# A change to a kernel

A Trainium2 kernel in raw Bass. Each change is traced through the code before it is run; then its result is given, and at the end why.

## The inputs

The reference program's inputs, by name, type and shape:

~~~text
L0_attn_hidden_states: float32 [4, 1024, 128]
L0_attn_Wq: float32 [128, 128]
L0_attn_bq: float32 [128]
L0_attn_Wk: float32 [8, 128]
L0_attn_Wv: float32 [8, 128]
L0_attn_bv: float32 [8]
L0_attn_Wo: float32 [128, 128]
L0_attn_bo: float32 [128]
L0_ffn_w_gate: int32 [384, 128]
L0_ffn_w_up: int32 [384, 128]
L0_ffn_w_down: int32 [128, 384]
L1_attn_Wq: float32 [128, 128]
L1_attn_bq: float32 [128]
L1_attn_Wk: float32 [128, 128]
L1_attn_bk: float32 [128]
L1_attn_Wv: float32 [128, 128]
L1_attn_bv: float32 [128]
L1_attn_Wo: float32 [128, 128]
L1_attn_bo: float32 [128]
L1_attn_beta: float32 [1]
L1_ffn_w_gate: int32 [384, 128]
L1_ffn_w_up: int32 [384, 128]
L1_ffn_w_down: int32 [128, 384]
~~~

## The kernel

This version passes the check below. Parts that the changes do not touch are left out, as marked.

~~~python
import numpy as np
import concourse.bass as bass
from concourse import mybir
from contextlib import ExitStack
F32 = mybir.dt.float32
BF16 = mybir.dt.bfloat16
I32 = mybir.dt.int32
ACT = mybir.ActivationFunctionType
ALU = mybir.AluOpType
AX = mybir.AxisListType
ds = bass.ds
B, T, D = 4, 1024, 128
P = 128
H0, HD = 16, 8
HID = 384
BLK = HID // P
NT = B * T // P
TPC = 4
CH = TPC * P
NC = B * T // CH
EPS = 1e-5
W_SCALE = float(np.float32(1.0 / 127.0))
Q_SCALE = HD ** -0.5
HG = 2
HPG = H0 // HG
PAIRS = B * HG
# ... lines 27 to 29 left out
A_STEPS = TPC * HPG
# ... lines 31 to 38 left out
def build(nc, x_in, wf_in, wi_in, vec_in, bo_in, out):
    ctx = ExitStack()
    with ctx:
        def sb(name, shape, dt=F32):
            return ctx.enter_context(nc.sbuf_tensor(name, shape, dt))
        def sem(name):
            return ctx.enter_context(nc.semaphore(name))
# ... lines 46 to 51 left out
        n_scr = nc.dram_tensor("n_scr", [PAIRS, P // HG, T], F32, kind="Internal").ap()
# ... lines 53 to 55 left out
        kf_rd = k_far.rearrange("i d (n t) -> i (d n) t", n=2)
        c_rd = c_scr.rearrange("i u (g r) t -> i u g r t", r=32)
        xres = sb("xres", [P, NT, D])
        xnT = sb("xnT", [P, B * T])
        wT = sb("wT", [P, NW, D])
# ... lines 61 to 67 stand in the diff
        bq0c, kvbc, bq1c, bk1c, bv1c = (cols[:, n:n + 1] for n in range(5))
        bq1s, bk1s, be = (cols[:, n:n + 1] for n in range(5, 8))
        q_bias, k_bias = cols[:, 8:9], cols[:, 9:10]
        nq_bias, nk_bias, nbe = (cols[:, n:n + 1] for n in range(10, 13))
        dq_b, dk_b = cols[:, 13:14], cols[:, 14:15]
        stats = sb("stats", [P, NT, 6])
        mv = sb("mv", [P, NT, 2])
        rstd = sb("rstd", [P, NT])
        vare = sb("vare", [P, NT])
        tmp32 = sb("tmp32", [P, NT])
        probs = sb("probs", [P, 2, 4, CH])
        xn = probs[:, :, :, :].rearrange("p a b n -> p (a b n)").rearrange("p (n d) -> p n d", d=D)
        v_st = sb("v_st", [P, 2, KT, 2, 32])
        qa = sb("qa", [P, 2, HPG, CH], BF16)
        ka = sb("ka", [P, 2, T], BF16)
        qb = sb("qb", [P, 2, HPG, CH], BF16)
        kb = sb("kb", [P, 2, T], BF16)
        negmax = sb("negmax", [P, 2, HPG, TPC])
        w_diff = sb("w_diff", [P, 2, D // 2])
        nm_turned = sb("nm_turned", [P, 2, HPG * TPC])
        nm_parts = sb("nm_parts", [P, 2, MROWS, HPG * TPC], BF16)
        ctx_raw = sb("ctx_raw", [P, 2, CH])
        sums = sb("sums", [P, 64])
        rsum = sb("rsum", [P, 64])
        arena = sb("arena", [P, ARENA])
# ... lines 93 to 101 left out
        qf = part(NC * CH).rearrange("p (c t) -> p c t", c=NC)
        nat_words = part(NW * D)
        int_words = part(18 * D)
        w_int = int_words.bitcast(I32).rearrange("p (n d) -> p n d", d=D)
        kvT, k_rest = part(T), part(T)
# ... lines 107 to 115 stand in the diff
        up0 = part(2 * CH).rearrange("p (s t) -> p s t", s=2)
        spare = carve(xnT, T)
        ctx_in, rec_in, ctx_n = (spare(T)[0:P // HG].rearrange("p (u t) -> p u t", u=2) for _ in range(3))
        part = carve(arena, 0)
        def two(n=1):
            return part(2 * n * CH).rearrange("p (s n t) -> p s n t", s=2, n=n)[:, :, 0 if n == 1 else slice(0, n), :]
        hid1, silu1, up1 = two(BLK), two(), two()
        (s_q, s_qn, s_k, s_kn, kv, kvn, c_kv, c_kvn, c_k, c_kn, p1, p2, p3, p4, attn) = (
            two() for _ in range(15))
        result = two().rearrange("p s (n d) -> p s n d", d=D)
        cn = qa[:].rearrange("p s h t -> p (s h t)").bitcast(F32)[:, 0:T]
        xn1 = qa[:].rearrange("p s h t -> p (s h t)").bitcast(F32)[:, T:2 * T].rearrange("p (n d) -> p n d", d=D)
        x1 = part(T).rearrange("p (n d) -> p n d", d=D)
        bt = 2 * TPC
        stats1, mv1 = stats[:, 0:bt, :], mv[:, 0:bt, :]
# ... lines 131 to 133 left out
        ps = ctx.enter_context(nc.psum_tensor("ps", [P, 8, CH], F32))
        ident_ready = sem("ident_ready")
        consts_ready = sem("consts_ready")
        x_loaded = [sem(f"x_loaded{n}") for n in range(NC)]
# ... lines 138 to 140 left out
        bo_loaded = sem("bo_loaded")
        kb_ones = sem("kb_ones")
        w_cast = sem("w_cast")
        wdiff_ready = sem("wdiff_ready")
        bq_scaled = sem("bq_scaled")
        bn_step = sem("bn_step")
# ... lines 147 to 152 stand in the diff
        kvT_ready = [sem(f"kvT_ready{n}") for n in range(2)]
        k_split = [sem(f"k_split{n}") for n in range(2)]
        k_stored = [sem(f"k_stored{n}") for n in range(HG)]
        v_turned = sem("v_turned")
        v_ones = sem("v_ones")
        v_all_ready = sem("v_all_ready")
        q_proj = sem("q_proj")
        q_f32 = sem("q_f32")
        q_step = sem("q_step")
        q_stored = [[sem(f"q_stored{n}_{g}") for g in range(HG)] for n in range(2)]
# ... lines 163 to 188 left out
        x_added = [sem(f"x_added{n}") for n in range(2)]
# ... lines 190 to 211 left out
        def wait(eng, s, count):
            if not isinstance(count, int) or count > 0:
                eng.wait_ge(s, count)
# ... lines 215 to 226 left out
        def is_last(b):
            return isinstance(b, int) and b == B - 1
        def is_last_pair(i):
            return isinstance(i, int) and i == PAIRS - 1
# ... lines 231 to 237 stand in the diff
            for dst, q, run in ((total, s_q, runs[0]), (other, s_qn, runs[1])):
                op(dst[:, tc, :], q[:, tc, :], run[:, tc, :], ALU.mult).then_inc(s, 1)
            eng.wait_ge(s, n + 2)
            op(total[:, tc, :], total[:, tc, :], other[:, tc, :], ALU.add).then_inc(s, 1)
# ... lines 242 to 249 left out
        def split_q(eng, c, step):
            s = c % 2
            parts = q_parts[:, s, :, :]
            if step == 0:
                eng.wait_ge(q_f32, c + 1)
                for g in range(HG):
                    wait(eng, q_stored[s][g], 64 * (c // 2))
            wait(eng, q_step, 4 * c + step)
            if step in (0, 2):
                dst, src = parts[:, step // 2, :], (qf[:, c, :], q_rest[:, s, :])[step // 2]
                copy = nc.scalar.copy if c >= SPLIT_FROM else nc.vector.tensor_copy
                copy(dst, src).then_inc(q_step, 1)
            else:
                dst, src, part = ((q_rest[:, s, :], qf[:, c, :], parts[:, 0, :]),
                                  (parts[:, 2, :], q_rest[:, s, :], parts[:, 1, :]))[step // 2]
                subtract = nc.gpsimd.tensor_tensor if c >= SPLIT_FROM else nc.vector.tensor_tensor
                subtract(dst, src, part, ALU.subtract).then_inc(q_step, 1)
        def split_k(eng, n, step):
            src, parts, rest = ((kvT0, k_parts0, k_rest0), (kvT, k_parts, k_rest))[n]
            if step == 0:
                eng.wait_ge(kvT_ready[n], 2)
            wait(eng, k_split[n], step)
            if step in (0, 2):
                copy = (nc.vector.tensor_copy, nc.scalar.copy)[n]
                copy(parts[:, 1 + step // 2, :], (src, rest)[step // 2][:, :]).then_inc(k_split[n], 1)
            else:
                dst, a, b = ((rest[:, :], src[:, :], parts[:, 1, :]),
                             (parts[:, 0, :], rest[:, :], parts[:, 2, :]))[step // 2]
# ... lines 278 to 280 left out
        def _(sp):
            for c in range(NC):
                sp.dma_start(xres[:, c * TPC:(c + 1) * TPC, :],
                             x_in.rearrange("b t d -> (b t) d")[c * CH:(c + 1) * CH, :]
                             .rearrange("(n p) d -> p n d", p=P)).then_inc(x_loaded[c], 16)
            def store_k(b, g, stored):
                rows = k_parts[32 * b:32 * b + HD, :, :] if b else k_parts0[0:HD, :, :]
                near = rows[:, 1:3, :].rearrange("p n t -> p (n t)").unsqueeze(1).broadcast_to([HD, 2, 2 * T])
                sp.dma_start(k_near[HG * b + g, :, :, :], near).then_inc(stored, 16)
                sp.dma_start(k_far[HG * b + g, :, :], rows[:, 0:2, :].rearrange("p n t -> p (n t)")).then_inc(stored, 16)
            def store_q(c, g):
                b, tc = divmod(c, 2)
                rows = slice(HPG * HD * g, HPG * HD * (g + 1))
                sp.wait_ge(q_step, 4 * c + 4)
                u = 2 * (HG * b + g) + tc
                for scr, j, m in ((q_near, 0, 0), (q_near, 1, 1), (q_far, 0, 0), (q_far, 1, 2)):
                    dst = scr[:, j, u, :, :].rearrange("d h t -> h d t")
                    sp.dma_start(dst, q_parts[rows, tc, m, :]).then_inc(q_stored[tc][g], 16)
            def stacks(q_dst, k_dst, low, i, par):
                qn = qn_rd[:, ds(2 * i + par, 1), :].broadcast_to([2 * HD, 2, HPG * CH])
                qf = qf_rd[:, ds(2 * i + par, 1), :].squeeze(1)
                kn = kn_rd[ds(i, 1)].squeeze(0)
                kf = kf_rd[ds(i, 1)].squeeze(0)
                address(sp, qn, qf, kn, kf)
                near, far = slice(low, low + 4 * HD), slice(low + 4 * HD, low + PROWS)
                return [(q_dst[near, par, :, :].rearrange("p h t -> p (h t)"), qn),
                        (q_dst[far, par, :, :].rearrange("p h t -> p (h t)"), qf),
                        (k_dst[near, par, :], kn), (k_dst[far, par, :], kf)]
            def load_a(i, par):
                u = 2 * i + par
                moves = stacks(qa, ka, UP, i, par)
                wait(sp, a_scores, A_STEPS * (u - 1))
                for dst, src in moves:
                    sp.dma_start(dst, src).then_inc(a_in[par], 16)
# ... lines 315 to 332 left out
            def store_ctx(i, par):
# ... lines 334 to 336 left out
                sp.dma_start(dst, ctx_raw[:, par, :]).then_inc(ctx_stored[par], 16)
# ... lines 338 to 350 left out
            def load_ctx(p):
                moves = []
                for par in range(2):
                    for s in range(2):
                        rows = slice(32 * s, 32 * s + 32)
                        moves.append((ctx_in[rows, par, :], c_rd[ds(p, 1), par, :, 8 * s:8 * s + 8, :].squeeze(0)))
                        moves.append((rec_in[rows, par, :], r_scr[ds(p, 1), par, :, s, :].squeeze(0).unsqueeze(1)
                                      .broadcast_to([4, HD, CH])))
# ... lines 359 to 371 left out
            store_k(0, 0, k_stored[0])
            store_q(0, 0)
            sp.wait_ge(k_stored[0], 32)
            sp.wait_ge(kb_ones, 32)
# ... lines 376 to 388 stand in the diff
                load_v(0, par)
            sp.wait_ge(k_split[1], 4)
# ... lines 391 to 406 stand in the diff
                    sp.wait_ge(a_scores, A_STEPS * UNITS)
                sp.wait_ge(ctx_n_stored, 16 * min(2 * b + 2, PAIRS))
                wait(sp, proj_done, 2 * b)
                sp.dma_start(cn, src).then_inc(cn_loaded, 16)
            def during(i):
# ... lines 412 to 420 left out
                if not last:
                    load_a(i + 1, 1)
# ... lines 423 to 433 left out
                if not last2:
                    load_a(i + 2, 0)
# ... lines 436 to 440 left out
            def store(b, tc):
                dst = out[ds(b, 1), tc * CH:(tc + 1) * CH, :].squeeze(0).rearrange("(n p) d -> p n d", p=P)
                address(sp, dst)
                sp.wait_ge(x_added[1], 2 * b + tc + 1)
# ... lines 445 to 454 left out
                if b == 0:
                    load_cn(3)
                store(b, 1)
            for tc in range(2):
# ... lines 459 to 465 stand in the diff
        @block.gpsimd
        def _(pool):
            nc.gpsimd.memset(ident[:, :], 0.0).then_inc(ident_ready, 1)
            pool.wait_ge(ident_ready, 1)
            nc.gpsimd.affine_select(out=ident[:, :], in_=ident[:, :], compare_op=ALU.not_equal, fill=1.0,
# ... lines 471 to 475 left out
            for s in range(2):
                nc.gpsimd.memset(v_all[:, :, :, s, 16 + s:17 + s], 1.0).then_inc(v_ones, 1)
            pool.wait_ge(consts_ready, 2)
            own = ident[:, :].rearrange("p (h e) -> p h e", e=2)
# ... lines 480 to 491 stand in the diff
                    n = BLK * c + k
                    slot = (BLK * tc + k) % 2
# ... lines 494 to 513 stand in the diff
                add_y0(pool, c)
            def normalise(p):
# ... lines 516 to 523 stand in the diff
                    split_max(pool, nc.gpsimd, 2 * p + 2)
            def den_product(b, tc):
                c = 2 * b + tc
                pool.wait_ge(scans, 3 * c + 1)
                wait(pool, den_done, c - 1)
                nc.gpsimd.tensor_tensor(p3[:, tc, :], s_q[:, tc, :], c_k[:, tc, :],
                                        ALU.mult).then_inc(den_step, 1)
# ... lines 531 to 535 left out
            def bias_x1(b):
                pool.wait_ge(proj_added, 2 * b + 2)
                for n in range(2):
                    nc.gpsimd.tensor_tensor(xres[:, ds(bt * b + TPC * n, TPC), :], x1[:, TPC * n:TPC * n + TPC, :],
                                            bo_b[:, 1, :].unsqueeze(1).broadcast_to([P, TPC, D]),
                                            ALU.add).then_inc(x1_biased, 1)
# ... lines 542 to 555 left out
        def _(act):
# ... lines 557 to 559 left out
            act.dma_start(bo_b[:, :, :], bo_in.partition_broadcast(P)).then_inc(bo_loaded, 16)
            def silu_and_up(layer, n, at, act_g, up):
                slot = at % 2
                wait(act, h_ready[layer], n - 1)
                for r in range(2):
                    act.wait_ge(gu_done[layer], 2 * n + r + 1)
                    src = ps[:, gu_bank(layer, 2 * at + r), :]
                    if r == 0:
                        nc.scalar.activation(act_g[:, slot, :], src, ACT.Silu).then_inc(gu_taken[layer], 1)
                    else:
                        nc.scalar.copy(up[:, slot, :], src).then_inc(gu_taken[layer], 1)
# ... lines 571 to 576 stand in the diff
                    rows, dst = ((slice(0, 32), kvT0), (slice(0, P), kvT))[n]
                    nc.scalar.activation(dst[:, h * CH:(h + 1) * CH], ps[rows, h, :], ACT.Identity,
                                         bias=kvbc[rows, :]).then_inc(kvT_ready[n], 1)
            def take_q(c):
                act.wait_ge(q_proj, c + 1)
                nc.scalar.activation(qf[:, c, :], ps[:, q_bank(c), :], ACT.Identity, bias=bq0c,
                                     scale=Q_SCALE).then_inc(q_f32, 1)
            def take_y0(c):
                act.wait_ge(y_done[0], c + 1)
                wait(act, x_added[0], c - 1)
                nc.scalar.copy(y_sb[:, c % 2, :], ps[:, 7, :]).then_inc(y_taken, 1)
            for c in range(EARLY):
                take_xnT0(c)
# ... lines 590 to 611 stand in the diff
            take_y0(1)
            for c in range(SPLIT_FROM, NC):
                for k in range(BLK):
                    silu_and_up(0, BLK * c + k, (BLK * c + k) % (2 * BLK), silu0, up0)
                    if k == 0:
                        split_q(act, c, 0)
                split_q(act, c, 2)
                take_y0(c - 1)
            nc.scalar.activation(be, be, ACT.Exp).then_inc(be_exp, 1)
            def normalise1(b):
                act.wait_ge(ln_step, LN_STEPS * (b + 1))
                wait(act, x1_turned, 2 * b)
                for t in range(bt):
                    nc.scalar.activation(xn1[:, t, :], x1[:, t, :], ACT.Identity, bias=nmr[:, t:t + 1],
                                         scale=rstd[:, t:t + 1]).then_inc(xn1_ready, 1)
            def take_xnT1(b):
                if b == 1:
                    act.wait_ge(ctx_n_ready, PAIRS)
                for n in range(2):
                    act.wait_ge(x1_turned, 2 * b + n + 1)
                    nc.scalar.copy(xnT1(b, n), ps[:, 3 - n, :]).then_inc(xnT1_ready, 1)
            def load_table(func):
                nc.scalar.activation(table[:, :], table[:, :], func)
            def take_ctx(i, par):
# ... lines 636 to 638 left out
                nc.scalar.copy(ctx_raw[:, par, :], ps[:, 7, :]).then_inc(ctx_taken, 1)
            def exps(i):
                for g in range(2 * GROUPS):
                    n = 2 * GROUPS * i + g
                    wait(act, pv_done, n - 1)
                    if is_first(i) and g == 1:
                        take_y0(NC - 1)
                    for k in range(4):
# ... lines 647 to 651 left out
                        nc.scalar.activation(probs[:, g % 2, k, :], ps[:, b_bank(g, k), :],
# ... lines 653 to 656 left out
            def mix(b):
                for tc in range(2):
# ... lines 659 to 661 left out
                    nc.scalar.activation(s_q[:, tc, :], ps[:, 0, :], ACT.Sigmoid, bias=q_bias,
                                         scale=be).then_inc(sig_ready, 1)
                    nc.scalar.activation(s_qn[:, tc, :], ps[:, 0, :], ACT.Sigmoid, bias=nq_bias,
                                         scale=nbe).then_inc(sig_ready, 1)
                    act.wait_ge(qk1_done, 2 * c + 2)
                    wait(act, scans, 3 * (c - 1))
                    nc.scalar.activation(s_k[:, tc, :], ps[:, 0, :], ACT.Sigmoid, bias=k_bias,
                                         scale=be).then_inc(sig_ready, 1)
                    nc.scalar.activation(s_kn[:, tc, :], ps[:, 0, :], ACT.Sigmoid, bias=nk_bias,
                                         scale=nbe).then_inc(sig_ready, 1)
                    load_table(ACT.Silu)
                    for k in range(BLK):
                        if tc == 1 and not is_last(b) and k == 2:
                            take_xnT1(b + 1)
                        silu_and_up(1, BLK * c + k, BLK * tc + k, silu1, up1)
# ... lines 677 to 682 left out
        def _(dve):
            nc.vector.memset(table[:, :], 0.0)
            def inverse_root(r, v, t, s, n):
                nc.vector.tensor_scalar(r.bitcast(I32), v.bitcast(I32), -0.5, ROOT_GUESS, ALU.mult, ALU.add
                                        ).then_inc(s, 1)
                for k in range(NEWTON):
                    at = n + 3 * k
                    dve.wait_ge(s, at + 1)
                    nc.vector.tensor_tensor(t, r, r, ALU.mult).then_inc(s, 1)
                    dve.wait_ge(s, at + 2)
                    nc.vector.scalar_tensor_tensor(out=t, in0=t, scalar=-0.5, in1=v, op0=ALU.mult,
                                                   op1=ALU.mult).then_inc(s, 1)
                    dve.wait_ge(s, at + 3)
                    nc.vector.scalar_tensor_tensor(out=r, in0=t, scalar=1.5, in1=r, op0=ALU.add,
                                                   op1=ALU.mult).then_inc(s, 1)
                dve.wait_ge(s, n + ROOT_STEPS)
            def statistics0(n):
                lo, hi = LN_GROUPS[n]
                m = hi - lo
                for t in range(lo, hi):
                    if t % TPC == 0:
                        dve.wait_ge(x_loaded[t // TPC], 16)
                    nc.vector.bn_stats(stats[:, t, :], xres[:, t, :]).then_inc(stats_step[n], 1)
                dve.wait_ge(stats_step[n], m)
                for t in range(lo, hi):
                    nc.vector.bn_aggr(mv[:, t, :], stats[:, t, :]).then_inc(stats_step[n], 1)
                dve.wait_ge(stats_step[n], 2 * m)
                nc.vector.tensor_scalar(vare[:, lo:hi], mv[:, lo:hi, 1], EPS, None, ALU.add).then_inc(stats_step[n], 1)
            def deviations0(n):
# ... lines 712 to 714 left out
                inverse_root(rstd[:, lo:hi], vare[:, lo:hi], tmp32[:, lo:hi], stats_step[n], at)
            def normalise0(c):
                for t in range(TPC * c, TPC * (c + 1)):
                    nc.vector.tensor_scalar(xn[:, t, :], xres[:, t, :], mv[:, t, 0:1], rstd[:, t:t + 1],
                                            ALU.subtract, ALU.mult).then_inc(xn_ready, 1)
            def cast_weights(n):
                dve.wait_ge(wi_loaded[n], 16)
                nc.vector.tensor_scalar(wT[:, 7 + 9 * n:16 + 9 * n, :], w_int[:, 9 * n:9 * n + 9, :], W_SCALE, None,
                                        ALU.mult).then_inc(w_cast, 1)
            def subtract_pairs():
                dve.wait_ge(wf_loaded[1], 16)
                for n, s in enumerate((W_Q1, W_K1)):
                    v = wT[:, s, :].rearrange("p (h e) -> p h e", e=2)
                    t = w_diff[:, n, :]
                    nc.vector.tensor_tensor(t, v[:, :, 0], v[:, :, 1], ALU.subtract).then_inc(wdiff_ready, 1)
                    dve.wait_ge(wdiff_ready, 3 * n + 1)
                    nc.vector.tensor_copy(v[:, :, 0], t).then_inc(wdiff_ready, 1)
                    nc.vector.tensor_scalar(v[:, :, 1], t, -1.0, None, ALU.mult).then_inc(wdiff_ready, 1)
            statistics0(0)
            deviations0(0)
            for c in range(EARLY):
                normalise0(c)
            dve.wait_ge(vec_loaded, 16)
            nc.vector.tensor_scalar(bq0c, bq0c, Q_SCALE, None, ALU.mult).then_inc(bq_scaled, 1)
# ... lines 739 to 751 stand in the diff
                dve.wait_ge(v_turned, h + 1)
                src = ps[:, 4 + h, :].rearrange("p (k b c) -> p b k c", b=B, c=32)[:, :, :, HD:2 * HD]
                for s in range(2):
                    for g in range(HG):
                        nc.vector.tensor_copy(v_all[:, g:PAIRS:HG, 4 * h:4 * h + 4, s, HD * s:HD * s + HD],
                                              src).then_inc(v_all_ready, 1)
            def max_step(a, pos):
                par, s = divmod(pos, A_STEPS)
# ... lines 760 to 762 left out
                nc.vector.tensor_reduce(negmax[:, par, h, tt:tt + 1], ps[:, slot:slot + 2, :], AX.XY,
                                        ALU.max, negate=True).then_inc(max_taken, 1)
            def turn_max(i, par):
                u = 2 * i + par
                dve.wait_ge(max_taken, A_STEPS * (u + 1))
                wait(dve, nm_step, MROWS * (u - 1))
                nc.vector.transpose(nm_turned[:, par, :], negmax[:, par, :, :].rearrange("p h t -> p (h t)")
# ... lines 770 to 782 stand in the diff
            def invert_sums(p):
                dve.wait_ge(sums_in, 16 * (p + 1))
                wait(dve, rsum_stored, 16 * p)
                nc.vector.reciprocal(rsum[:, :], sums[:, :]).then_inc(rsum_ready, 1)
            def maxima(i):
                for g in range(2 * GROUPS):
                    for r in range(2):
                        x = START_A + 2 * g + r
                        a = 2 * A_STEPS * i + x
                        if not (isinstance(a, int) and a >= UNITS * A_STEPS):
                            max_step(a, x % (2 * A_STEPS))
                        if r == 0 and g == TURN_MAX:
                            turn_max(i, 1)
                        if r == 0 and g == GROUPS + TURN_MAX and not is_last_pair(i):
                            turn_max(i + 1, 0)
# ... lines 798 to 803 stand in the diff
            dve.wait_ge(be_step, 2)
            nc.vector.tensor_tensor(q_bias, dq_b, be, ALU.mult).then_inc(be_step, 1)
            nc.vector.tensor_tensor(k_bias, dk_b, be, ALU.mult).then_inc(be_step, 1)
            nc.vector.tensor_scalar(nbe, be, -1.0, None, ALU.mult).then_inc(be_step, 1)
            dve.wait_ge(be_step, 4)
            nc.vector.tensor_scalar(nq_bias, q_bias, -1.0, None, ALU.mult).then_inc(be_step, 1)
            nc.vector.tensor_scalar(nk_bias, k_bias, -1.0, None, ALU.mult).then_inc(be_step, 1)
            def add_proj(b, n):
# ... lines 812 to 817 stand in the diff
                                        ALU.add).then_inc(proj_added, 1)
            def statistics(b):
                dve.wait_ge(proj_added, 2 * b + 2)
                for t in range(bt):
                    nc.vector.bn_stats(stats1[:, t, :], x1[:, t, :]).then_inc(bn_step, 1)
                dve.wait_ge(bn_step, bt * (b + 1))
                for t in range(bt):
                    nc.vector.bn_aggr(mv1[:, t, :], stats1[:, t, :]).then_inc(ln_step, 1)
                dve.wait_ge(ln_step, LN_STEPS * b + bt)
                nc.vector.tensor_scalar(vare[:, 0:bt], mv1[:, :, 1], EPS, None, ALU.add).then_inc(ln_step, 1)
# ... lines 828 to 834 stand in the diff
                    nc.vector.tensor_scalar(xn1[:, t, :], x1[:, t, :], mv1[:, t, 0:1], rstd[:, t:t + 1],
                                            ALU.subtract, ALU.mult).then_inc(xn1_ready, 1)
                for n in range(2):
                    dve.wait_ge(x1_turned, n + 1)
                    nc.vector.tensor_copy(xnT1(0, n), ps[:, 3 - n, :]).then_inc(xnT1_ready, 1)
            def products(b, tc):
# ... lines 841 to 843 left out
                for dst, k in ((kv, s_k), (kvn, s_kn)):
                    nc.vector.scalar_tensor_tensor(out=dst[:, tc, :], in0=ps[:, 2, :], scalar=bv1c,
                                                   in1=k[:, tc, :], op0=ALU.add, op1=ALU.mult
                                                   ).then_inc(kv_ready, 1)
            def running_sums(b, tc):
# ... lines 849 to 853 left out
                for dst, k in ((c_k, s_k), (c_kv, kv), (c_kvn, kvn)):
                    start = 0.0 if tc == 0 else dst[:, 0, CH - 1:CH]
                    nc.vector.tensor_tensor_scan(dst[:, tc, :], ps[:, ONES_BANK, :], k[:, tc, :], start,
                                                 ALU.mult, ALU.add).then_inc(scans, 1)
            def last_den():
# ... lines 859 to 861 left out
                nc.vector.tensor_tensor(p3[:, 1, :], s_q[:, 1, :], c_k[:, 1, :], ALU.mult).then_inc(den_step, 1)
            def divide(b, tc):
                c = 2 * b + tc
                dve.wait_ge(den_done, c + 1)
                nc.vector.reciprocal(p4[:, tc, :], ps[:, DEN_BANK, :]).then_inc(rden_ready, 1)
# ... lines 867 to 869 left out
                nc.vector.tensor_tensor(attn[:, tc, :], p1[:, tc, :], p4[:, tc, :], ALU.mult).then_inc(attn_ready, 1)
            def add_y1(tc, b):
# ... lines 872 to 874 left out
                nc.vector.tensor_tensor(result[:, tc, :, :], xres[:, ds(bt * b + TPC * tc, TPC), :],
                                        ps[:, 7, :].rearrange("p (n d) -> p n d", d=D),
                                        ALU.add).then_inc(x_added[1], 1)
# ... lines 878 to 884 left out
            nc.vector.memset(ps[:, ONES_BANK, :], 1.0).then_inc(ones_ready, 1)
# ... lines 886 to 908 left out
            for tc in range(2):
                add_y1(tc, B - 1)
        @block.tensor
        def _(pe):
# ... lines 913 to 918 stand in the diff
                nc.tensor.matmul(ps[:, gu_bank(layer, at), :], wT[:, (W_GATE, W_UP)[r][layer] + k, :], rhs,
                                 start=True, stop=True).then_inc(gu_done[layer], 1)
            def gates0(c):
                for n in range(2 * BLK * c, 2 * BLK * (c + 1)):
                    gate_or_up(0, n, n % (4 * BLK), xnT[:, c * CH:(c + 1) * CH])
            def down0(c, t):
                if t == 0:
                    pe.wait_ge(h_ready[0], BLK * (c + 1))
                    wait(pe, y_taken, c)
                for k in range(BLK):
                    last = nc.tensor.matmul(ps[:, 7, t * D:(t + 1) * D], hid0[:, c % 2, k, t * P:(t + 1) * P],
                                            wT[:, W_DOWN[0] + k, :], start=(k == 0), stop=(k == BLK - 1))
                if t == TPC - 1:
                    last.then_inc(y_done[0], 1)
            def project_kv(n):
                for h in range(2):
                    for b in range((1, B)[n]):
                        last = nc.tensor.matmul(ps[32 * b:32 * b + 32, h, :], wT[:, W_KV0, 0:32],
                                                xnT[:, b * T + h * CH:b * T + (h + 1) * CH], start=True, stop=True)
                    last.then_inc(kv_proj[n], 1)
            def project_q(c):
                nc.tensor.matmul(ps[:, q_bank(c), :], wT[:, W_Q0, :], xnT[:, c * CH:(c + 1) * CH],
                                 start=True, stop=True).then_inc(q_proj, 1)
            def turn_v():
                pe.wait_ge(kvT_ready[1], 2)
                pe.wait_ge(gu_taken[0], 2 * BLK * SPLIT_FROM)
                for h in range(2):
                    for n in range(4):
                        k = 4 * h + n
# ... lines 948 to 961 stand in the diff
                m -= TPC - 2
                c, r = divmod(m, 2 * BLK + TPC)
                c += SPLIT_FROM
                if r < 2 * BLK:
                    if m == 0:
                        pe.wait_ge(q_f32, NC)
                    n = 2 * BLK * c + r
                    gate_or_up(0, n, n % (4 * BLK), xnT[:, c * CH:(c + 1) * CH])
# ... lines 970 to 976 stand in the diff
                last.then_inc(x_turned, 1)
            for c in range(EARLY):
                turn_xn0(c)
# ... lines 980 to 992 stand in the diff
            gates0(EARLY)
            for c in range(2 * EARLY, NC):
                turn_xn0(c)
            pe.wait_ge(xnT_ready, NC)
# ... lines 997 to 1001 left out
            def project_ctx(b, n):
# ... lines 1003 to 1008 left out
                for t in range(TPC):
                    last = nc.tensor.matmul(ps[:, 3, t * D:(t + 1) * D],
# ... lines 1011 to 1013 left out
            def turn_xn1(b, n):
                pe.wait_ge(xn1_ready, bt * b + TPC * (n + 1))
# ... lines 1016 to 1019 left out
                for t in range(TPC):
                    last = turn(ps[:, 3 - n, t * P:(t + 1) * P], xn1[:, n * TPC + t, :])
                last.then_inc(x1_turned, 1)
            def a_half(a, pos, loads, half):
                par, s = divmod(pos, A_STEPS)
                tt, h = divmod(s, HPG)
                rows = slice(UP, UP + PROWS)
# ... lines 1027 to 1030 left out
                if a < START_A and half == 1:
                    if s == 0:
                        pe.wait_ge(b_in[par], B_LOADS)
                    rows, q, k = slice(0, PROWS), qb, kb
                else:
                    q, k = qa, ka
                mm = nc.tensor.matmul(ps[:, 2 * (pos % 2) + half, :], q[rows, par, h, tt * P:(tt + 1) * P],
# ... lines 1038 to 1043 left out
            def b_score(i, g, k):
# ... lines 1045 to 1047 left out
                rows = slice(0, PROWS + MROWS)
# ... lines 1049 to 1055 left out
                nc.tensor.matmul(ps[:, b_bank(g, k), :], kb[rows, par, kt * P:(kt + 1) * P],
                                 qb[rows, par, 4 * slot + k, :], start=True, stop=True
                                 ).then_inc(b_scores, 1)
            def pv(i, g, half):
# ... lines 1060 to 1062 left out
                cols = slice(half * CH // 2, (half + 1) * CH // 2)
# ... lines 1064 to 1066 left out
                for q in range(4):
                    last = nc.tensor.matmul(ps[32 * q:32 * q + 32, 7, cols], v_st[:, par, kt, slot, :],
# ... lines 1069 to 1073 left out
            for a in range(START_A):
                a_step(a, a, 0)
                upto = PIECES * (a + 1) // START_A
# ... lines 1077 to 1080 left out
            pe.wait_ge(gu_taken[0], 2 * BLK * NC)
            def main(i):
                for g in range(2 * GROUPS):
                    x = START_A + 2 * g
                    a = 2 * A_STEPS * i + x
                    more = not (isinstance(a, int) and a >= UNITS * A_STEPS)
                    for k in range(2):
                        b_score(i, g, k)
                        if more:
                            a_half(a, x % (2 * A_STEPS), i + 1, k)
                    before = (i, g - 1) if g > 0 else None if is_first(i) else (i - 1, 2 * GROUPS - 1)
                    if before:
                        if is_first(i) and g == 1:
                            pe.wait_ge(y_taken, NC)
                        pv(*before, 0)
                    else:
                        for t in range(2):
                            down0(NC - 1, t)
                    for k in range(2):
                        b_score(i, g, 2 + k)
                        if more:
                            a_half(a + 1, (x + 1) % (2 * A_STEPS), i + 1, k)
                    if before:
                        pv(*before, 1)
                    else:
                        for t in range(2, TPC):
                            down0(NC - 1, t)
# ... lines 1108 to 1115 left out
            def qv(b, tc):
# ... lines 1117 to 1120 left out
                nc.tensor.matmul(ps[:, 0, :], wT[:, W_Q1, :], xnT1(b, tc), start=True, stop=True).then_inc(qk1_done, 1)
                wait(pe, kv_ready, 2 * c)
                nc.tensor.matmul(ps[:, 2, :], wT[:, W_V1, :], xnT1(b, tc), start=True, stop=True).then_inc(v1_done, 1)
            def key(b, tc):
                c = 2 * b + tc
                pe.wait_ge(sig_ready, 4 * c + 2)
                nc.tensor.matmul(ps[:, 0, :], wT[:, W_K1, :], xnT1(b, tc), start=True, stop=True).then_inc(qk1_done, 1)
            def pair_sums(b, tc):
# ... lines 1129 to 1131 left out
                nc.tensor.matmul(ps[:, DEN_BANK, :], pair[:, :], p3[:, tc, :], start=True, stop=True
                                 ).then_inc(den_done, 1)
            def gates_and_ups(b, tc, blocks=range(2 * BLK)):
                for r in blocks:
                    at = 2 * BLK * tc + r
                    gate_or_up(1, 4 * BLK * b + at, at, xnT1(b, tc))
            def project(b, tc):
                c = 2 * b + tc
                pe.wait_ge(h_ready[1], BLK * (c + 1))
                wait(pe, x_added[1], c)
                for n in range(TPC):
                    for k in range(BLK):
                        nc.tensor.matmul(ps[:, 7, n * D:(n + 1) * D], hid1[:, tc, k, n * P:(n + 1) * P],
# ... lines 1145 to 1147 left out
                for n in range(TPC):
                    last = nc.tensor.matmul(ps[:, 7, n * D:(n + 1) * D], attn[:, tc, n * P:(n + 1) * P], wT[:, W_O1, :],
# ... lines 1150 to 1155 left out
            def mix(b):
# ... lines 1157 to 1176 left out
                gates_and_ups(b, 1, range(TPC, 2 * BLK))
            batches(mix)
            pair_sums(B - 1, 1)
            for tc in range(2):
                project(B - 1, tc)
A_LOADS, B_LOADS = 16 * 4, 16 * 4
MBLK = P // 32
# ... lines 1184 to 1191 stand in the diff
ROOT_GUESS, NEWTON = 1597463007.0, 3
ROOT_STEPS = 1 + 3 * NEWTON
LN_STEPS = 2 * TPC + 1 + ROOT_STEPS + 1
GU_BANKS = (3, 2)
DEN_BANK, ONES_BANK = 1, 6
_INS = ['L0_attn_hidden_states', 'weights', 'int_weights', 'vectors', 'output_biases']
def _layout(np, i):
    pairs = [np.ascontiguousarray(i[f"L0_attn_W{n}"]).T for n in "qkv"]
    kv0 = np.concatenate([pairs[1], pairs[2], np.zeros((D, D - 2 * HD), np.float32)], axis=1)
# ... lines 1201 to 1203 left out
    for n in range(2):
        ints += [i[f"L{n}_ffn_w_gate"].T, i[f"L{n}_ffn_w_up"].T,
                 i[f"L{n}_ffn_w_down"].T.reshape(BLK, P, D).transpose(1, 0, 2).reshape(P, BLK * D)]
    int_weights = np.concatenate(ints, axis=1).reshape(P, 6 * BLK, D)
# ... lines 1208 to 1212 left out
    vectors = np.stack([i['L0_attn_bq'], kvb.reshape(-1), bq1, bk1, i['L1_attn_bv'], swapped(bq1), swapped(bk1),
                        np.broadcast_to(i['L1_attn_beta'], (P,))], axis=1)
# ... lines 1215 to 1217 left out
def kernel(**inputs):
# ... lines 1219 to 1229 left out
    args.append(nc.dram_tensor("out_0_dram", (B, T, D), F32, kind="ExternalOutput").ap())
# ... lines 1231 to 1233 left out
~~~

## The check

Each version is built for the chip and then run in the instruction-level simulator with its race detector on. The run must end, and the outputs must be finite and agree with the reference within bounds. A version can fail by a data race, a semaphore race, a deadlock, NaN or inf, wrong values, a read of memory that it has not written, or a refusal by the build. The simulator fills memory that was never written with NaN and refuses most reads of bytes that still belong to an earlier tile.

## Change 1, to the kernel above

~~~diff
--- before.py
+++ after.py
@@ -61,7 +61,7 @@
         ident = sb("ident", [P, P])
         pair = sb("pair", [P, P])
         table = sb("table", [P, 1])
-        nmr = sb("nmr", [P, 2 * TPC])
+        nmr = sb("nmr", [P, NT])
         ones_row = sb("ones_row", [MROWS, T], BF16)
         bo_b = sb("bo_b", [P, 2, D])
         cols = sb("cols", [P, 24])
@@ -107,9 +107,9 @@
         k_parts = part(3 * T // 2).bitcast(BF16).rearrange("p (n t) -> p n t", n=3)
         q_rest = part(2 * CH).rearrange("p (s t) -> p s t", s=2)
         q_parts = part(3 * CH).bitcast(BF16).rearrange("p (s n t) -> p s n t", s=2, n=3)
-        kvT0 = qf[0:32, 1:3, :].rearrange("p c t -> p (c t)")
-        k_parts0 = qf[0:32, 3:6, :].rearrange("p c t -> p (c t)").bitcast(BF16).rearrange("p (n t) -> p n t", n=3)
-        k_rest0 = qf[0:32, 6:8, :].rearrange("p c t -> p (c t)")
+        kvT0 = qf[0:32, 2:4, :].rearrange("p c t -> p (c t)")
+        k_parts0 = qf[0:32, 4:7, :].rearrange("p c t -> p (c t)").bitcast(BF16).rearrange("p (n t) -> p n t", n=3)
+        k_rest0 = ctx_raw[0:32, :, :].rearrange("p u t -> p (u t)")
         y_sb = part(2 * CH).rearrange("p (s t) -> p s t", s=2)
         hid0 = nat_words[:, 0:2 * BLK * CH].rearrange("p (s n t) -> p s n t", s=2, n=BLK)
         silu0 = int_words[:, 0:2 * CH].rearrange("p (s t) -> p s t", s=2)
@@ -147,6 +147,8 @@
         x_biased = sem("x_biased")
         stats_step = [sem(f"stats_step{n}") for n in range(2)]
         xn_ready = sem("xn_ready")
+        xn_late = sem("xn_late")
+        nmr_ready = sem("nmr_ready")
         x_turned = sem("x_turned")
         xnT_ready = sem("xnT_ready")
         kv_proj = [sem(f"kv_proj{n}") for n in range(2)]
@@ -231,7 +233,7 @@
         def gu_bank(layer, at):
             return 4 + at % GU_BANKS[layer]
         def q_bank(c):
-            return 4 + (c + 1) % 3 if c else 7
+            return 4 + c % 3 if c >= EARLY else (7, 3)[c]
         def b_bank(g, k):
             return 4 + (4 * g + k) % 3
         def weigh(eng, op, tc, total, other, runs, s, n):
@@ -376,13 +378,13 @@
             sp.wait_ge(q_stored[0][0], 64)
             load_a(0, 0)
             load_b(0, 0)
+            store_q(1, 0)
             store_k(0, 1, k_stored[0])
-            store_q(0, 1)
-            store_q(1, 0)
             sp.wait_ge(q_stored[1][0], 64)
             load_a(0, 1)
             load_b(0, 1)
-            store_q(1, 1)
+            for c in range(2):
+                store_q(c, 1)
             sp.wait_ge(v_ones, 3)
             sp.wait_ge(v_all_ready, 8)
             for par in range(2):
@@ -391,16 +393,20 @@
             for b in range(1, B):
                 for g in range(HG):
                     store_k(b, g, k_stored[1])
-            for c in range(2, NC):
+            for c in range(2, 5):
                 for g in range(HG):
                     store_q(c, g)
             load_m(0, 0)
             sp.wait_ge(k_stored[0], 32 * HG)
+            sp.wait_ge(q_stored[0][1], 64)
+            load_a(1, 0)
+            for c in range(5, NC):
+                for g in range(HG):
+                    store_q(c, g)
             sp.wait_ge(k_stored[1], 32 * (B - 1) * HG)
             for tc in range(2):
                 for g in range(HG):
                     sp.wait_ge(q_stored[tc][g], 64 * B)
-            load_a(1, 0)
             def load_cn(b):
                 src = n_scr[ds(2 * b, 2)].rearrange("i r t -> (i r) t")
                 if b == 0:
@@ -459,7 +465,7 @@
                 sp.wait_ge(out_stored[tc], 16 * B)
         def add_y0(pool, c):
             pool.wait_ge(y_taken, c + 1)
-            pool.wait_ge(x_biased, c + 1)
+            pool.wait_ge((xn_ready, xn_late)[c // XN_LATE], TPC * (c % XN_LATE + 1))
             tiles = xres[:, TPC * c:TPC * (c + 1), :]
             nc.gpsimd.tensor_tensor(tiles, tiles, y_sb[:, c % 2, :].rearrange("p (n d) -> p n d", d=D),
                                     ALU.add).then_inc(x_added[0], 1)
@@ -480,12 +486,6 @@
             both = pair[:, :].rearrange("p (h e) -> p h e", e=2)
             for e in range(2):
                 nc.gpsimd.tensor_tensor(both[:, :, e], own[:, :, 0], own[:, :, 1], ALU.add).then_inc(pair_ready, 1)
-            def bias_x(c):
-                pool.wait_ge(bo_loaded, 16)
-                pool.wait_ge(xn_ready, TPC * (c + 1))
-                tiles = xres[:, TPC * c:TPC * (c + 1), :]
-                nc.gpsimd.tensor_tensor(tiles, tiles, bo_b[:, 0, :].unsqueeze(1).broadcast_to([P, TPC, D]),
-                                        ALU.add).then_inc(x_biased, 1)
             def hidden(layer, c, tc, act_g, up, hid, blocks=range(BLK)):
                 wait(pool, y_done[layer], c - 1)
                 for k in blocks:
@@ -494,20 +494,16 @@
                     pool.wait_ge(gu_taken[layer], 2 * n + 2)
                     nc.gpsimd.tensor_tensor(hid[:, tc, k, :], act_g[:, slot, :], up[:, slot, :],
                                             ALU.mult).then_inc(h_ready[layer], 1)
-            for c in range(EARLY):
-                bias_x(c)
             for c in range(SPLIT_FROM):
                 hidden(0, c, c % 2, silu0, up0, hid0)
                 if c == EARLY:
                     add_y0(pool, 0)
             split_k(pool, 1, 1)
-            bias_x(EARLY)
             split_k(pool, 1, 3)
             for c in range(SPLIT_FROM, NC):
                 hidden(0, c, c % 2, silu0, up0, hid0, range(2))
                 split_q(pool, c, 1)
                 hidden(0, c, c % 2, silu0, up0, hid0, range(2, BLK))
-                bias_x(c)
                 split_q(pool, c, 3)
                 add_y0(pool, c - 2)
             for c in range(NC - 2, NC):
@@ -516,8 +512,15 @@
                 pool.wait_ge(ctx_loaded, 128 * (p + 1))
                 wait(pool, ctx_n_stored, 16 * p)
                 nc.gpsimd.tensor_tensor(ctx_n, ctx_in, rec_in, ALU.mult).then_inc(ctx_n_ready, 1)
+            def bias_x(c):
+                pool.wait_ge(bo_loaded, 16)
+                pool.wait_ge(x_added[0], c + 1)
+                tiles = xres[:, TPC * c:TPC * (c + 1), :]
+                nc.gpsimd.tensor_tensor(tiles, tiles, bo_b[:, 0, :].unsqueeze(1).broadcast_to([P, TPC, D]),
+                                        ALU.add).then_inc(x_biased, 1)
             for p in range(PAIRS):
                 split_max(pool, nc.gpsimd, 2 * p + 1)
+                bias_x(p)
                 if p:
                     normalise(p - 1)
                 if p < PAIRS - 1:
@@ -571,6 +574,10 @@
             def take_xnT0(c):
                 act.wait_ge(x_turned, c + 1)
                 nc.scalar.copy(xnT[:, c * CH:(c + 1) * CH], ps[:, 2 + c % 2, :]).then_inc(xnT_ready, 1)
+            def normalise_late(t):
+                act.wait_ge(nmr_ready, 1)
+                nc.scalar.activation(xn[:, t, :], xres[:, t, :], ACT.Identity, bias=nmr[:, t:t + 1],
+                                     scale=rstd[:, t:t + 1]).then_inc(xn_late, 1)
             def take_kv(n):
                 for h in range(2):
                     act.wait_ge(kv_proj[n], h + 1)
@@ -590,22 +597,28 @@
             act.wait_ge(vec_loaded, 16)
             take_kv(0)
             act.wait_ge(bq_scaled, 1)
-            take_q(0)
+            for c in range(EARLY):
+                take_q(c)
             for n in range(EARLY * BLK):
                 silu_and_up(0, n, n, silu0, up0)
             act.dma_start(wT[:, W_O0:7, :], wf_in[:, W_O0:7, :]).then_inc(wf_loaded[1], 16)
             act.dma_start(w_int[:, 9:18, :], wi_in[:, 9:18, :]).then_inc(wi_loaded[1], 16)
             for c in range(EARLY, 2 * EARLY):
                 take_xnT0(c)
+            for t in range(TPC):
+                normalise_late(TPC * XN_LATE + t)
             take_y0(0)
             for n in range(EARLY * BLK, SPLIT_FROM * BLK):
                 silu_and_up(0, n, n % (2 * BLK), silu0, up0)
+                if n < SPLIT_FROM * BLK - 1:
+                    for t in range(2):
+                        normalise_late(NT - TPC + 2 * (n - EARLY * BLK) + t)
             for c in range(2 * EARLY, NC):
                 take_xnT0(c)
             take_kv(1)
             split_k(act, 1, 0)
             act.wait_ge(k_stored[0], 32 * HG)
-            for c in range(1, NC):
+            for c in range(EARLY, NC):
                 take_q(c)
                 if c == 4:
                     split_k(act, 1, 2)
@@ -739,13 +752,17 @@
             cast_weights(0)
             statistics0(1)
             deviations0(1)
+            late = slice(TPC * XN_LATE, NT)
+            nc.vector.scalar_tensor_tensor(out=nmr[:, late], in0=mv[:, late, 0], scalar=-1.0, in1=rstd[:, late],
+                                           op0=ALU.mult, op1=ALU.mult).then_inc(nmr_ready, 1)
             for c in range(EARLY, 2 * EARLY):
                 normalise0(c)
             for step in range(4):
                 split_k(dve, 0, step)
-            for step in range(4):
-                split_q(dve, 0, step)
-            for c in range(2 * EARLY, NC):
+            for c in range(EARLY):
+                for step in range(4):
+                    split_q(dve, c, step)
+            for c in range(2 * EARLY, XN_LATE):
                 normalise0(c)
             dve.wait_ge(v_ones, 3)
             for h in range(2):
@@ -770,13 +787,10 @@
                                     ).then_inc(negmax_turned, 1)
             for a in range(START_A):
                 max_step(a, a)
-                for c in range(1, SPLIT_FROM):
-                    if a == SPLIT_AT * c:
+                if a == SPLIT_AT:
+                    for c in range(EARLY, SPLIT_FROM):
                         for step in range(4):
                             split_q(dve, c, step)
-                if a == A_STEPS - 4:
-                    cast_weights(1)
-                    subtract_pairs()
                 if a == A_STEPS:
                     turn_max(0, 0)
                     split_max(dve, nc.vector, 0)
@@ -798,6 +812,8 @@
                     if g == 9 and not is_first(i):
                         invert_sums(i - 1)
             pairs(maxima)
+            cast_weights(1)
+            subtract_pairs()
             dve.wait_ge(be_exp, 1)
             nc.vector.tensor_tensor(dq_b, bq1c, bq1s, ALU.subtract).then_inc(be_step, 1)
             nc.vector.tensor_tensor(dk_b, bk1c, bk1s, ALU.subtract).then_inc(be_step, 1)
@@ -812,6 +828,7 @@
                 if n == 0:
                     wait(dve, xn1_ready, bt * b)
                     wait(dve, x1_biased, 2 * b)
+                dve.wait_ge(x_biased, 2 * b + n + 1)
                 dve.wait_ge(proj_done, 2 * b + n + 1)
                 nc.vector.tensor_tensor(x1[:, TPC * n:TPC * n + TPC, :], xres[:, ds(bt * b + TPC * n, TPC), :],
                                         ps[:, 3, :].rearrange("p (n d) -> p n d", d=D),
@@ -828,7 +845,7 @@
             def normalise(b):
                 dve.wait_ge(ln_step, LN_STEPS * b + bt + 1)
                 inverse_root(rstd[:, 0:bt], vare[:, 0:bt], tmp32[:, 0:bt], ln_step, LN_STEPS * b + bt + 1)
-                nc.vector.scalar_tensor_tensor(out=nmr[:, :], in0=mv1[:, :, 0], scalar=-1.0, in1=rstd[:, 0:bt],
+                nc.vector.scalar_tensor_tensor(out=nmr[:, 0:bt], in0=mv1[:, :, 0], scalar=-1.0, in1=rstd[:, 0:bt],
                                                op0=ALU.mult, op1=ALU.mult).then_inc(ln_step, 1)
             def first_input():
                 for t in range(bt):
@@ -913,6 +930,8 @@
             def turn(dst, src):
                 return nc.tensor.transpose(dst, src, ident[:, :])
             pe.wait_ge(ident_ready, 2)
+            for n in range(WARM_UP):
+                nc.tensor.matmul(ps[:, 7, 0:P], ident[:, :], ident[:, :], start=True, stop=True)
             def gate_or_up(layer, n, at, rhs):
                 k, r = at // 2 % BLK, at % 2
                 wait(pe, gu_taken[layer], n + 1 - GU_BANKS[layer])
@@ -948,14 +967,14 @@
                         last = turn(ps[:, 4 + h, n * P:(n + 1) * P], kvT[:, k * P:(k + 1) * P])
                     last.then_inc(v_turned, 1)
             def piece0(m):
-                if m < NC - 1:
-                    c = m + 1
-                    if c in (2, 3):
-                        pe.wait_ge(v_all_ready, 4 * (c - 1))
-                    wait(pe, q_f32, c - 2 if c > 3 else 0)
+                if m < NC - EARLY:
+                    c = m + EARLY
+                    if c in (3, 4):
+                        pe.wait_ge(v_all_ready, 4 * (c - 2))
+                    wait(pe, q_f32, c - 2 if c > 4 else 0)
                     project_q(c)
                     return
-                m -= NC - 1
+                m -= NC - EARLY
                 if m < TPC - 2:
                     down0(1, 2 + m)
                     return
@@ -970,7 +989,7 @@
                 else:
                     down0(c - 1, r - 2 * BLK)
             def turn_xn0(c):
-                pe.wait_ge(xn_ready, TPC * (c + 1))
+                pe.wait_ge((xn_ready, xn_late)[c // XN_LATE], TPC * (c % XN_LATE + 1))
                 wait(pe, xnT_ready, c - 1)
                 for n in range(TPC):
                     last = turn(ps[:, 2 + c % 2, n * P:(n + 1) * P], xn[:, TPC * c + n, :])
@@ -980,13 +999,14 @@
             pe.wait_ge(wf_loaded[0], 16)
             pe.wait_ge(xnT_ready, EARLY)
             project_kv(0)
-            project_q(0)
+            for c in range(EARLY):
+                project_q(c)
             pe.wait_ge(w_cast, 1)
             for c in range(EARLY):
                 gates0(c)
+            pe.wait_ge(q_f32, EARLY)
             for c in range(EARLY, 2 * EARLY):
                 turn_xn0(c)
-            pe.wait_ge(q_f32, 1)
             for t in range(TPC):
                 down0(0, t)
             pe.wait_ge(xnT_ready, EARLY + 1)
@@ -1184,8 +1204,9 @@
 M_LOADS = MROWS * MBLK
 START_A = A_STEPS + AHEAD
 EARLY = 2
-SPLIT_FROM, SPLIT_AT = 3, 5
-PIECES = NC - 1 + TPC - 2 + (2 * BLK + TPC) * (NC - SPLIT_FROM)
+SPLIT_FROM, SPLIT_AT = 3, 14
+XN_LATE, WARM_UP = 6, 28
+PIECES = NC - EARLY + TPC - 2 + (2 * BLK + TPC) * (NC - SPLIT_FROM)
 LN_GROUPS = ((0, 2 * TPC), (2 * TPC, NT))
 TURN_MAX = (A_STEPS - AHEAD) // 2
 PROJECT_AT, TURN_AT = 13, 21
~~~

### Trace

1. Diff, in order.
 - `nmr` widens to [P, NT] (+96 bytes per partition).
 - `kvT0` moves to qf chunks 2-3, `k_parts0` to 4-6, `k_rest0` to `ctx_raw`.
 - New semaphores `xn_late`, `nmr_ready`.
 - `q_bank`: 7, 3 for c=0,1, then 4+c%3.
 - SP reorders `store_q`/`store_k`, and issues `load_m(0, 0)` and `load_a(1, 0)` before the stores of c=5..7.
 - `add_y0` waits on `xn_ready`/`xn_late`. `bias_x` moves into the pair loop.
 - ACT gains `normalise_late` and an early `take_q(1)`.
 - DVE computes `nmr`, splits q 0 and 1 early, stops `normalise0` at chunk 5, and moves `cast_weights(1)` and `subtract_pairs` behind `pairs(maxima)`. `add_proj` waits `x_biased`.
 - PE gains 28 warm-up matmuls in bank 7, an early `project_q(1)`, a new `piece0` split and new constants.

2. `nmr`. Is it written before ACT reads it? `late` is 24:32. DVE forms it after `deviations0(1)`, whose `inverse_root` ends in `dve.wait_ge(s, n + ROOT_STEPS)`; `mv` was covered by `stats_step` 2m. ACT waits `nmr_ready` 1 before each tile, which also covers `rstd` and the loads of xres. The later narrow use is `nmr[:, 0:bt]`, 8 columns, matching in0 and in1. Space growth is negligible.

3. Late tiles. ACT normalises 24..27, then for n=6 and n=7 tiles 28,29 and 30,31; n=8 is excluded. The total is 8. PE for c=6 waits `xn_late` 4, for c=7 waits 8; c=5 waits `xn_ready` 24, and DVE supplies 6*4=24. All eight ACT writes precede `take_xnT0(4)` on ACT, so nothing circular arises: PE's turn of 6 waits only on ACT work that is already ahead. `add_y0(7)` waits `xn_late` 8, so xres is overwritten only after its last read as normalise input.

4. Banks for early q. Warm-up and `project_q(0)` both write bank 7 from PE; the Trainium skill says matmuls start and complete in program order. No other engine uses bank 7 then. `project_q(1)` writes bank 3, last used by the turn of chunk 1; `pe.wait_ge(xnT_ready, EARLY)` shows ACT's read done. The next bank 3 writer is `turn_xn0(3)`, behind `pe.wait_ge(q_f32, EARLY)`, and `down0(0, t)` in bank 7 is behind the same wait. These close.

5. Later q banks: c=2..7 use 6,4,5,6,4,5. Bank 6 at c=2 was freed by `gu_taken` 18 in `turn_v`. Banks 4 and 5 hold turned v: c=3 waits `v_all_ready` 4, c=4 waits 8, and each half makes 4 increments. c=5 waits `q_f32` 3, which means q 2 was taken; c=7 waits 5, which means q 4 was taken. Correct.

6. Aliases in qf. `take_q` 0 and 1 write chunks 0-1, disjoint from `kvT0` at 2-3. Chunks 2..7 are written after `act.wait_ge(k_stored[0], 32 * HG)`, which follows both `store_k(0, g)` reads of `k_parts0`; their data needed `k_split` 4, so `kvT0` and `k_rest0` are finished with. `ctx_raw` is 2*512=1024 words, equal to T, and ACT's first `take_ctx` is later on the same queue. Closed.

7. Early SP order. `store_q(1, 0)` needs `q_step` 8: DVE splits 0 and 1 before chunk 4, needing `q_f32` 2 from ACT, which PE's two early projections feed. `store_k(0, 1)` then follows, releasing ACT's k_stored wait. `split_q(dve, 2)` at a=14 needs `q_stored[0][1]` 64; SP issues `store_q(0, 1)` after loads that wait on no score (u-1 ≤ 0). No cycle.

8. `sp.wait_ge(q_stored[0][1], 64)` after `store_q(2, 1)` and `store_q(4, 1)` were issued: can their increments meet it? `store_q(2, 1)` waits `q_step` 12, made after `split_q(dve, 2)` waited for that same 64. The first 64 had therefore landed before any later increment was issued. No semaphore race follows. The k data for pair 1 is covered by `k_stored[0]` 64, and qa slot 0 by `a_scores` 32.

9. `load_a(1, 0)` before `store_q(5, g)`: can ACT's `split_q(act, 7, 0)` block the scores that SP waits for? It needs `q_stored[1]` 192, thus `store_q(5)`, thus `a_scores` 32 and whatever `load_m(0, 0)` needs, presumably the DVE split at a=32. For c=5 and c=6 the needed stores are 3 and 4, already ahead of it. ACT stalls with `gu_taken` 44. PE's gate n waits n-2, so n=46 passes and n=47 waits 45. That gate is piece 8+40+5=53. PIECES is 8-2+2+50=58. With START_A=36, a=31 reaches 58*32//36=51 pieces and a=32 reaches 53, pieces 0..52. So step 32 is issued before piece 53, and DVE can finish a=32. With START_A=34, a=31 would reach 54 and block. AHEAD is left out; any value of 3 or more escapes, since 58*32//35=53.

10. `bias_x` in the pair loop: p=0..7 covers all 8 chunks, since PAIRS=NC=8. It waits `x_added[0]` p+1; `add_y0(7)` precedes the loop on Pool. The consumer is `add_proj`, whose rows bt*b+4n are chunk 2b+n, and it waits `x_biased` 2b+n+1. The removed wait in `add_y0` is replaced by the normalise counts and by `bias_x` waiting on `x_added`. Pool needs DVE's `turn_max` here, which comes before `add_proj`. Sound.

11. `cast_weights(1)` late: are its inputs still intact? w_int rows 9..17 start 1152 words into `int_words`; `silu0` takes 1024. The second arena layout overlaps w_int, but its visible writers (the scans, sigmoids, silu1 and x1 among them) come from the layer-1 flow that starts with `add_proj`, behind this cast on DVE's FIFO. PE's waits on `w_cast` 2 and `wdiff_ready` are left out; one placed before `main` would now hang, but no printed line shows one there.

12. Warm-up operands: ident [P, P] is filled before `ident_ready` 2, N=128 fits one bank, the output is PSUM. `Identity` on ACT with [P, 1] bias and scale is already used in this kernel. Legal.

13. Weighing. The riskiest new arrangement is the SP order around `load_a(1, 0)`, closed by the piece count when AHEAD is at least 3. The second is the late weight cast, whose consumer waits are unseen. No certain fault was found, so a pass is forecast, with deadlock as the main residual risk.

Verdict before the run: it passes the check (chance of passing: 76 in 100).

### Result

The version deadlocked.

~~~text
DeadlockException: Deadlock detected!
simulate(): machine quiescent with 20 timeline(s) still parked — deadlock:
  Core 0: ACT waits for PL, PL waits for ACT.
  Core 0: ACT is stuck at I-1196 (TensorCopy, kernel.py:263): q_step (Sem142) is 8 and must be >= 12. PL I-7
~~~

## Trying a fix

ACT waits for `q_step` 12, with 8 reached: this is `split_q(act, 3, 0)`, needing DVE's split of chunk 2. The message is cut after "PL I-7". ACT has taken gates 18 and 19, so `gu_taken` is 20; PE's gate 23 waits for 21. It is piece 8+5=13. DVE splits chunk 2 only after `max_step(14)`, so PE must issue step 14 first. After step 13 PE owes 58*14//START_A pieces: piece 13 comes sooner for START_A up to 58, hence the cycle. `SPLIT_AT` 14 set it off; trace step 7 checked only the stores. A repair can place the split before piece 13 blocks PE. At 8, the quota after step 7 is 464//START_A, at most 13 pieces for START_A of 34 or more. Lowering `SPLIT_AT` keeps the new piece order.

~~~diff
--- before.py
+++ after.py
@@ -1205,5 +1205,5 @@
 START_A = A_STEPS + AHEAD
 EARLY = 2
-SPLIT_FROM, SPLIT_AT = 3, 14
+SPLIT_FROM, SPLIT_AT = 3, 8
 XN_LATE, WARM_UP = 6, 28
 PIECES = NC - EARLY + TPC - 2 + (2 * BLK + TPC) * (NC - SPLIT_FROM)
~~~

Step 8 is issued before piece 13, so DVE can split chunk 2 and release ACT. The split itself needs `q_f32` 3, fed by piece 0, and `q_stored[0]` 64 for both g, fed by stores ahead of any score-dependent load that is printed. No count or space changes. The main remaining risk is a second fault hidden so far: an unseen PE wait on the late weight cast, or a race in the late reuse of the arena. Chance of passing: 80 in 100.

The patched version passed the check.

The run confirms that the early split ends the deadlock and that no later fault shows; the patched version was not run on a chip. It cures the fault and gives up only the place after step 14: maxima 9 to 14 now queue behind chunk 2's split. Pacing the pieces in `upto` more slowly is another place for a repair, which was not run. That each step is followed by its quota of pieces rests on left-out lines. Trace step 7 checked more than "only the stores": it also followed the early `q_f32` 2.

## Why change 1 failed

A split on DVE's in-order queue that comes after a score step needs PE to issue that step before any piece that waits, directly or through ACT, for that split. The rule comes from the code's counts. Before the change, chunk 2 was split after step 10, within that limit. A chip would hang too (not run): the Trainium skill's hang page lists unsatisfiable semaphore waits as a usual cause.

The trace in hindsight. Step 7 went wrong. For "`split_q(dve, 2)` at a=14" it looked at the SP side, `q_stored[0][1]`, and closed with "No cycle." It never asked whether PE reaches a=14 while ACT waits for that split. Step 9 had every tool, and ran them only for c=7: gate 47, piece 53, `load_a`. The same sum for c=3 was needed. The changed `SPLIT_AT` was listed in step 1 only among "new constants".

AHEAD is left out, but the passing kernel bounds START_A. There PIECES was 59 and gate 23 was piece 14, so, with the pieces issued after each step, 59*10//START_A had to stay at or below 14, hence START_A at least 40. The 34 that the patch needs is therefore met, and step 9's concern about a=32 closes. Step 13's "No certain fault was found" rested on step 7. Its second worry, the late weight cast, did not show in the run of the patched version.

To carry over. When a change moves one engine's work to a later trip of a loop fed by another engine, count what the feeding engine must issue before that trip, and check for each chunk, the first included, whether any of it waits for the moved work.
